# A change to a kernel

A Trainium2 kernel in Tile. Each change is traced through the code before it is run; then its result is given, and at the end why.

## The inputs

From the reference program:

~~~python
kernel_name = 'mk_hybrid_d1_jaxref_r4_695f6b'
~~~

The reference program's inputs, by name, type and shape:

~~~text
L0_attn_a_x: float32 [8, 512, 256]
L0_attn_a_Wp1: float32 [256, 256]
L0_attn_a_bp1: float32 [256]
L0_attn_a_Wp2: float32 [256, 256]
L0_attn_a_bp2: float32 [256]
L0_attn_a_conv_w: float32 [256, 256]
L0_attn_a_conv_b: float32 [256]
L0_attn_a_Wa: float32 [256, 256]
L0_attn_a_ba: float32 [256]
L0_attn_a_Wx: float32 [256, 256]
L0_attn_a_bx: float32 [256]
L0_attn_a_Lam: float32 [256]
L0_attn_a_Wp3: float32 [256, 256]
L0_attn_a_bp3: float32 [256]
L0_attn_b_x_re: float32 [512]
L0_attn_b_x_im: float32 [512]
L0_attn_b_nu_log: float32 [512]
L0_attn_b_theta_log: float32 [512]
L0_attn_b_gamma_log: float32 [512]
L0_attn_b_B_re: float32 [512, 256]
L0_attn_b_B_im: float32 [512, 256]
L0_attn_b_C_re: float32 [256, 512]
L0_attn_b_C_im: float32 [256, 512]
L0_attn_b_D: float32 [256, 256]
L0_ffn_qweights: int32 [6, 256, 256]
L0_ffn_scales: float32 [6, 256, 16]
L0_ffn_biases: float32 [6, 256]
L0_ffn_lora_a: float32 [6, 32, 256]
L0_ffn_lora_b: float32 [6, 256, 32]
L0_ffn_ln_gamma: float32 [3, 256]
L0_ffn_ln_beta: float32 [3, 256]
~~~

## The kernel

This version passes the check below. Lines that stand in the diff are not repeated here, as marked.

~~~python
# ... lines 1 to 3 stand in the diff
import concourse.tile as tile
from concourse import mybir
from concourse._compat import with_exitstack
from concourse.masks import make_identity
F32 = mybir.dt.float32
F32R = mybir.dt.float32r
I32 = mybir.dt.int32
AF = mybir.ActivationFunctionType
ALU = mybir.AluOpType
PSUM = bass.MemoryType.PSUM
P = 128
D = 256
NCH = 8
# ... lines 17 to 22 stand in the diff
        "x_re", "x_im", "theta", "nu", "gam"]
VW = [2] * 19 + [4] * 5
VOFF = dict(zip(VECS, np.cumsum([0] + VW[:-1]).tolist()))
VN = sum(VW)
INV_2PI = 0x28be60db9391054a7f09d5f47d4d377036d8a5664f10e4107f9458eaf7aef158
# ... lines 28 to 72 stand in the diff
    def col(name, j, n=1):
# ... lines 74 to 102 stand in the diff
        wtiles(name)
        split(WH[name], WL[name], src, eng_h, eng_l)
    def weight_half(name, k, src):
        if name not in WH:
            wtiles(name)
        A.activation(WH[name][:, k, :], src, AF.Copy)
        V.tensor_tensor(WL[name][:, k, :], src, WH[name][:, k, :], ALU.subtract)
# ... lines 110 to 118 stand in the diff
    V.memset(ones_f, 1.0 / D)
    eps_t = ctile([P, 1], F32, "eps")
    V.memset(eps_t, EPS)
    CE = [1.9875691500E-4, 1.3981999507E-3, 8.3334519073E-3, 4.1665795894E-2, 1.6666665459E-1, 5.0000001201E-1]
# ... lines 123 to 135 stand in the diff
        V.tensor_tensor(g, r, v, ALU.is_gt)
        eng.tensor_tensor(o, r, g, ALU.subtract)
        return o
    def pow2(k, n, eng):
        t = sm(n, I32)
        eng.tensor_scalar(t, k, 127.0, 8388608.0, ALU.add, ALU.mult)
        return t.bitcast(F32)
    def exp_cols(src, n, eng):
        x = sm(n)
        eng.tensor_scalar(x, src, -87.0, 88.0, ALU.max, ALU.min)
        v = sm(n)
        eng.tensor_scalar(v, x, LOG2E, 0.5, ALU.mult, ALU.add)
        k = sfloor(v, n, eng)
        r = sm(n)
        V.scalar_tensor_tensor(r, k, -LN2A, x, ALU.mult, ALU.add)
        r2 = sm(n)
        V.scalar_tensor_tensor(r2, k, -LN2B, r, ALU.mult, ALU.add)
        z = sm(n)
        eng.tensor_tensor(z, r2, r2, ALU.mult)
        y = sm(n)
        eng.tensor_scalar(y, r2, CE[0], CE[1], ALU.mult, ALU.add)
        for c in CE[2:]:
            t = sm(n)
            eng.tensor_tensor(t, y, r2, ALU.mult)
            y = sm(n)
            eng.tensor_scalar(y, t, c, 1.0, ALU.add, ALU.mult)
        t = sm(n)
        eng.tensor_tensor(t, y, z, ALU.mult)
        u = sm(n)
        eng.tensor_tensor(u, t, r2, ALU.add)
        p = pow2(k, n, eng)
        o = sm(n)
        V.scalar_tensor_tensor(o, u, 1.0, p, ALU.add, ALU.mult)
        return o
    def exp_cols_fma(src, n, eng):
        def fma(a, b, c):
            o = sm(n)
            for j in range(n):
                A.activation(o[:, j:j + 1], a[:, j:j + 1], AF.Identity,
                             scale=b[:, j:j + 1] if not isinstance(b, float) else b,
                             bias=c[:, j:j + 1])
            return o
        def cst(v):
            t = sm(n)
            eng.memset(t, v)
            return t
        x = sm(n)
        eng.tensor_scalar(x, src, -87.0, 88.0, ALU.max, ALU.min)
        v = fma(x, LOG2E, cst(0.5))
        k = sfloor(v, n, eng)
        r = fma(k, -LN2A, x)
        r = fma(k, -LN2B, r)
        z = sm(n)
        eng.tensor_tensor(z, r, r, ALU.mult)
        y = cst(CE[0])
        for c in CE[1:]:
            y = fma(y, r, cst(c))
        y = fma(y, z, r)
        p = pow2(k, n, eng)
        o = sm(n)
        V.scalar_tensor_tensor(o, y, 1.0, p, ALU.add, ALU.mult)
        return o
    lamv = col("Lam", 0, 2)
    nl = sm(2)
    V.tensor_scalar(nl, lamv, -1.0, 1.0, ALU.mult, ALU.mult)
    na = sm(2)
    V.tensor_tensor(na, nl, lamv, ALU.min)
    ex = exp_cols(na, 2, V)
    den = sm(2)
    V.tensor_scalar(den, ex, 2.0, 1.0, ALU.add, ALU.mult)
    rden = sm(2)
    V.reciprocal(rden, den)
    sq_ = sm(2)
    V.tensor_tensor(sq_, ex, rden, ALU.mult)
    s2 = sm(2)
    V.tensor_tensor(s2, sq_, sq_, ALU.mult)
    acc = sm(2)
    V.memset(acc, 1.0 / 17)
    for d in (15, 13, 11, 9, 7, 5, 3, 1):
        t = sm(2)
        V.tensor_tensor(t, acc, s2, ALU.mult)
        acc = sm(2)
        V.tensor_scalar(acc, t, 1.0 / d, 1.0, ALU.add, ALU.mult)
    lp = sm(2)
    V.scalar_tensor_tensor(lp, acc, 2.0, sq_, ALU.mult, ALU.mult)
    sp = sm(2)
    V.scalar_tensor_tensor(sp, nl, 0.0, lp, ALU.max, ALU.add)
    kk = ctile([P, 2], F32, "kk")
    V.tensor_scalar(kk, sp, -4.0, 1.0, ALU.mult, ALU.mult)
    hba = ctile([P, 4], F32, "hba")
    V.tensor_scalar(hba, col("ba", 0, 4), 0.5, 1.0, ALU.mult, ALU.mult)
# ... lines 227 to 235 stand in the diff
        ps = vbank()
        for h in range(2):
            T.matmul(ps[:, :D], wp2[:, h, mt * P:(mt + 1) * P], cwt[:, h, :], start=h == 0, stop=h == 1)
        weight_half("p2c", mt, ps[:, :D])
        ps = vbank()
        for h in range(2):
            T.matmul(ps[:, :1], cwt[:, h, mt * P:(mt + 1) * P], col("bp2", h), start=h == 0, stop=h == 1)
        V.tensor_tensor(bc[:, mt:mt + 1], ps[:, :1], col("conv_b", mt), ALU.add)
    weight("a", load_w(w_a[2]))
    weight("x", load_w(w_a[3]))
    w3 = load_w(w_a[4])
    w3h = stile()
# ... lines 248 to 331 stand in the diff
    def ffn_weight(l):
        q = load_w(q_t[l], dt=I32)
        scb = load_w(sc[l])
        lab = load_w(la[l], (32, 2, D))
        lat, lbt = lab[:, 0, :], lab[:, 1, :]
        w = stile()
        V.tensor_scalar(w, q, -7.5, 1.0 / 7.5, ALU.add, ALU.mult)
        V.tensor_tensor(w, w, scb, ALU.mult)
        for k in range(2):
            ps = vbank()
            T.matmul(ps[:, :D], lat[:, k * P:(k + 1) * P], lbt, start=True, stop=True)
            V.tensor_tensor(w[:, k, :], w[:, k, :], ps[:, :D], ALU.add)
        if l % 2 == 0:
            m = sm(2)
            V.tensor_reduce(m, w, axis=mybir.AxisListType.X, op=ALU.add)
            V.tensor_scalar(m, m, 1.0 / D, 1.0, ALU.mult, ALU.mult)
            for k in range(2):
                V.tensor_scalar(w[:, k, :], w[:, k, :], m[:, k:k + 1], 1.0, ALU.subtract, ALU.mult)
            ps = vbank()
            for k in range(2):
                T.matmul(ps[:, :1], ones_f, col(f"b{l}", k), start=k == 0, stop=k == 1)
            for k in range(2):
                V.tensor_tensor(cbias[:, l + k:l + k + 1], col(f"b{l}", k), ps[:, :1], ALU.subtract)
        weight(f"f{l}", w)
    def mean_of(s_tile):
        ps = vbank()
# ... lines 358 to 436 stand in the diff
        gam = exp_cols(col("gam", 0, 4), 4, G)
        g2, g2n = sm(4), sm(4)
        G.tensor_scalar(g2, gam, 2.0, 1.0, ALU.mult, ALU.mult)
        G.tensor_scalar(g2n, gam, -2.0, 1.0, ALU.mult, ALU.mult)
        th = exp_cols_fma(col("theta", 0, 4), 4, G)
        r = th
        parts = []
        for e in range(120, -12, -12):
            d_, dm = sm(4), sm(4)
            G.tensor_scalar(dm, r, 2.0 ** -e, MAGIC, ALU.mult, ALU.add)
            G.tensor_scalar(d_, dm, -MAGIC, 1.0, ALU.add, ALU.mult)
            r2 = sm(4)
            V.scalar_tensor_tensor(r2, d_, -(2.0 ** e), r, ALU.mult, ALU.add)
            parts.append((e, d_))
            r = r2
        tot = sm(4)
        G.tensor_scalar(tot, r, 1.0 / (2.0 * np.pi), 1.0, ALU.mult, ALU.mult)
        def frac(v):
            t, o = sm(4), sm(4)
            G.tensor_scalar(t, v, MAGIC, -MAGIC, ALU.add, ALU.add)
            G.tensor_tensor(o, v, t, ALU.subtract)
            return o
        for e, d_ in parts:
            pa, pb, pc = turn_parts(e)
            for p_ in (pc, pb):
                t = sm(4)
                V.scalar_tensor_tensor(t, d_, p_, tot, ALU.mult, ALU.add)
                tot = t
            a_ = sm(4)
            G.tensor_scalar(a_, d_, pa, 1.0, ALU.mult, ALU.mult)
            t = sm(4)
# ... lines 468 to 474 stand in the diff
        V.scalar_tensor_tensor(cs, sh_, -2.0, sh_, ALU.mult, ALU.mult)
        lre, lim = sm(4), sm(4)
        V.scalar_tensor_tensor(lre, cs, 1.0, mod, ALU.add, ALU.mult)
        G.tensor_tensor(lim, sn, mod, ALU.mult)
        xr, xi = col("x_re", 0, 4), col("x_im", 0, 4)
        def mul(a, b):
            t = sm(4)
            G.tensor_tensor(t, a, b, ALU.mult)
            return t
        cre, cim = sm(4), sm(4)
        G.tensor_tensor(cre, mul(lre, xr), mul(lim, xi), ALU.subtract)
        G.tensor_tensor(cim, mul(lre, xi), mul(lim, xr), ALU.add)
# ... lines 487 to 494 stand in the diff
        for i, cc, gg in ((0, cre2, g2), (1, cim2, g2n)):
            for j in range(2):
                bn, ct = load_w(b_nat[i][:, 2 * j:2 * j + 2]), load_w(bc_t[i][:, 2 * j:2 * j + 2])
                for h in range(2):
                    for jb in range(2):
                        T.matmul(acc_c[jb][:, :1], ct[:, h, jb * P:(jb + 1) * P], cc[:, 2 * j + h:2 * j + h + 1], start=n == 0, stop=n == 7)
                    G.tensor_scalar(ct[:, h, :], ct[:, h, :], gg[:, 2 * j + h:2 * j + h + 1], 1.0, ALU.mult, ALU.mult)
                    for ib in range(2):
                        T.matmul(acc_m[ib][:, :D], bn[:, h, ib * P:(ib + 1) * P], ct[:, h, :], start=n == 0, stop=n == 7)
                    n += 1
        for jb in range(2):
            V.tensor_copy(cb[:, jb:jb + 1], acc_c[jb][:, :1])
        for ib in range(2):
            V.tensor_tensor(dt_[:, ib, :], dt_[:, ib, :], acc_m[ib][:, :D], ALU.add)
        weight("m", dt_)
    def exp_neg(v):
# ... lines 511 to 547 stand in the diff
    a = {k: np.asarray(v) for k, v in inputs.items()}
    def get(block, name):
        return a[f"L0_{block}_{name}"]
    def rows(w):
        return w.reshape(-1, P, w.shape[-1]).transpose(1, 0, 2)
    def cols(v):
        return v.reshape(-1, P).T
    x = get("attn_a", "x")
    bias, gamma, beta = get("ffn", "biases"), get("ffn", "ln_gamma"), get("ffn", "ln_beta")
    parts = {n: get("attn_a", n) for n in ("bp1", "bp2", "conv_b", "ba", "bx", "Lam", "bp3")}
    parts.update({f"b{i}": bias[i] for i in range(6)})
    parts.update({f"g{i}": gamma[i] for i in range(3)})
    parts.update({f"e{i}": beta[i] for i in range(3)})
    parts.update({"x_re": get("attn_b", "x_re"), "x_im": get("attn_b", "x_im"), "theta": get("attn_b", "theta_log"),
                  "nu": get("attn_b", "nu_log"), "gam": get("attn_b", "gamma_log")})
    ins = {
        "x_tok": x.reshape(NCH, 4, P, D).transpose(0, 2, 1, 3),
        "x_cm": x.reshape(NCH, TOK, 2, P).transpose(0, 3, 2, 1),
        "w_a": np.stack([rows(get("attn_a", "Wp1").T), rows(get("attn_a", "Wp2")), rows(get("attn_a", "Wa").T),
                         rows(get("attn_a", "Wx").T), rows(get("attn_a", "Wp3").T)]),
        "c_t": rows(get("attn_a", "conv_w").T),
        "q_t": np.stack([rows(w.T) for w in get("ffn", "qweights")]),
        "sc": np.stack([rows(np.repeat(w, 16, axis=1).T) for w in get("ffn", "scales")]),
        "la": np.stack([get("ffn", "lora_a"), get("ffn", "lora_b").transpose(0, 2, 1)], axis=2),
        "b_nat": np.stack([rows(get("attn_b", "B_re")), rows(get("attn_b", "B_im"))]),
        "bc_t": np.stack([rows(get("attn_b", "C_re").T), rows(get("attn_b", "C_im").T)]),
        "d_t": rows(get("attn_b", "D").T),
        "vecs": np.concatenate([cols(parts[n]) for n in VECS], axis=1),
    }
    nc = bacc.Bacc("TRN2", target_bir_lowering=False, num_devices=1)
    arrays = {f"in_{n}": np.ascontiguousarray(v) for n, v in ins.items()}
    args = [nc.dram_tensor(n, v.shape, mybir.dt.from_np(v.dtype), kind="ExternalInput").ap() for n, v in arrays.items()]
    args.append(nc.dram_tensor("out_0", (NCH, P, 2, TOK), F32, kind="ExternalOutput").ap())
    with tile.TileContext(nc) as tc:
        hybrid_kernel(tc, *args)
    r = run_bass_kernel_spmd(nc, [arrays], core_ids=[0])
    y = r.results[0]["out_0"]
    return np.ascontiguousarray(y.transpose(0, 3, 2, 1).reshape(NCH, TOK, D))
~~~

## The check

Each version is built for the chip and then run in the instruction-level simulator with its race detector on. The run must end, and the outputs must be finite and agree with the reference within bounds. A version can fail by a data race, a semaphore race, a deadlock, NaN or inf, wrong values, a read of memory that it has not written, or a refusal by the build. The simulator fills memory that was never written with NaN and refuses most reads of bytes that still belong to an earlier tile. Tile gives a tile its slot at its first write; tiles of one tag take their slots in the order in which the code first writes them, while other ready work may be reordered; a deadlock over slots is found when the kernel is built.

## Change 1, to the kernel above

~~~diff
--- before.py
+++ after.py
@@ -1,3 +1,4 @@
+import heapq
 from contextlib import ExitStack
 import numpy as np
 import concourse.bass as bass
@@ -17,6 +18,13 @@
 TOK = 512
 GRP = 4
 AG = 2
+NY, NW = 4, 2
+RING = {"sm": 64, "hh": 2, "gh": 2, "z": 5, "u4": 4, "t2": 27, "bst": 2, "bmv": 2, "bve": 2, "rq_i": 2, "rq_j": 2, "rq_t": 4, "rq_y": 4}
+TA, TF, TB = 15.0, 5.8, 4.2
+DE, DG, DM = 6.0, 7.0, 10.0
+F0 = NCH * TA + 6
+B0 = F0 + 3 * NCH * TF
+F1 = B0 + NCH * TB
 EPS = 1e-5
 VECS = ["bp1", "bp2", "conv_b", "ba", "bx", "Lam", "bp3",
         "b0", "b1", "b2", "b3", "b4", "b5", "g0", "g1", "g2", "e0", "e1", "e2",
@@ -28,45 +36,254 @@
 def turn_parts(e):
     f = (INV_2PI << e) % (1 << 256)
     return [float(((f >> (256 - 12 * (i + 1))) & 0xFFF) / 2.0 ** (12 * (i + 1))) for i in range(3)]
+class Buf:
+    def __init__(self, pool, tag, slots, shape, dtype, name):
+        self.pool, self.tag, self.slots, self.shape, self.dtype, self.name = pool, tag, slots, tuple(shape), dtype, name
+        self.parts = self.shape[1] if len(self.shape) == 3 else 1
+        self.tile, self.last = None, [None] * self.parts
+        self.readers = [[] for _ in range(self.parts)]
+        self.first, self.users = None, 0
+    def get(self):
+        if self.tile is None:
+            self.tile = self.pool.tile(list(self.shape), self.dtype, tag=self.tag, bufs=self.slots, name=self.name)
+        return self.tile
+class View:
+    def __init__(self, buf, steps=(), shape=None, parts=None, whole=True):
+        self.buf, self.steps, self.whole = buf, steps, whole
+        self.shape = buf.shape if shape is None else shape
+        self.parts = range(buf.parts) if parts is None else parts
+    def __getitem__(self, idx):
+        shape = np.broadcast_to(np.int8(0), self.shape)[idx].shape
+        parts = self.parts
+        if self.whole and self.buf.parts > 1 and isinstance(idx, tuple) and len(idx) > 1:
+            k = idx[1]
+            parts = [k] if isinstance(k, int) else list(range(self.buf.parts))[k]
+        return View(self.buf, self.steps + (lambda a: a[idx],), shape, parts, False)
+    def bitcast(self, dt):
+        return View(self.buf, self.steps + (lambda a: a.bitcast(dt),), self.shape, self.parts, self.whole)
+    def as_shape(self, *free):
+        names = "abc"[:len(self.shape) - 1]
+        new = "xyz"[:len(free)]
+        flat = "p " + " ".join(names) + " -> p (" + " ".join(names) + ")"
+        split = "p (" + " ".join(new) + ") -> p " + " ".join(new)
+        dims = dict(zip(new, free))
+        return View(self.buf, self.steps + (lambda a: a.rearrange(flat).rearrange(split, **dims),),
+                    (self.shape[0],) + free, self.parts, False)
+    def ap(self):
+        a = self.buf.get()
+        for f in self.steps:
+            a = f(a)
+        return a
+class Op:
+    __slots__ = "i eng method args kw dur table phase deps nblock succ allocs frees start end".split()
+class Program:
+    def __init__(self, nc, tc):
+        self.nc, self.tc, self.ops = nc, tc, []
+        self.engines = {"PE": nc.tensor, "ACT": nc.scalar, "DVE": nc.vector, "POOL": nc.gpsimd, "SP": nc.sync}
+        self.phase, self.table = 0, None
+        self.tags = {}
+    def engine(self, name):
+        program = self
+        class Proxy:
+            def __getattr__(self, method):
+                return lambda *a, **k: program.add(name, method, a, k)
+        return Proxy()
+    def add(self, eng, method, args, kw):
+        o = Op()
+        o.i, o.eng, o.method, o.args, o.kw = len(self.ops), eng, method, args, kw
+        o.dur = duration(eng, method, args, kw)
+        o.table = TABLE.get(args[2]) if method == "activation" else None
+        if o.table and o.table != self.table:
+            self.table, self.phase = o.table, self.phase + 1
+        o.phase = self.phase if o.table else None
+        deps, o.allocs = set(), []
+        o.succ, o.frees = [], []
+        views = [v for v in list(args) + list(kw.values()) if isinstance(v, View)]
+        for n, v in enumerate(views):
+            write = v is args[0]
+            b = v.buf
+            if b.first is None:
+                assert write, (method, b.name)
+                b.first = o
+                if b.slots:
+                    o.allocs.append(b)
+            elif b.slots:
+                deps.add(b.first)
+            for p in v.parts:
+                if b.last[p] is not None:
+                    deps.add(b.last[p])
+                if write:
+                    deps.update(b.readers[p])
+        for v in views:
+            for p in v.parts:
+                if v is args[0]:
+                    v.buf.last[p], v.buf.readers[p] = o, []
+                else:
+                    v.buf.readers[p].append(o)
+        for b in {v.buf for v in views}:
+            if b.slots:
+                b.users += 1
+                o.frees.append(b)
+        deps.discard(o)
+        o.deps = deps
+        for d in deps:
+            d.succ.append(o)
+        o.nblock = len(deps)
+        self.ops.append(o)
+    def schedule(self):
+        free_at = {e: 0.0 for e in self.engines}
+        slots, order = {}, {}
+        for o in self.ops:
+            for b in o.allocs:
+                slots.setdefault(b.tag, [0.0] * b.slots)
+                order.setdefault(b.tag, []).append(b)
+        for q in order.values():
+            q.reverse()
+        left, ended = {}, {}
+        phases = {}
+        for o in self.ops:
+            if o.phase is not None:
+                phases[o.phase] = phases.get(o.phase, 0) + 1
+        phase, table, dma = 1, None, 0.0
+        ready = {e: [] for e in self.engines}
+        for o in self.ops:
+            if o.nblock == 0:
+                ready[o.eng].append(o)
+        done = []
+        while len(done) < len(self.ops):
+            best = None
+            for e, q in ready.items():
+                cand, lim = [], None
+                for o in q:
+                    if o.phase is not None and o.phase != phase:
+                        continue
+                    t = free_at[e]
+                    for d in o.deps:
+                        t = max(t, d.end + (SEM if d.eng != e else 0.0))
+                    if o.table and o.table != table:
+                        t += SWITCH
+                    ok = True
+                    for b in o.allocs:
+                        if order[b.tag][-1] is not b or not slots[b.tag]:
+                            ok = False
+                            break
+                        t = max(t, min(slots[b.tag]) + SEM)
+                    if ok:
+                        cand.append((t, o))
+                if not cand:
+                    continue
+                lim = min(t for t, _ in cand) + SLACK[e]
+                t, o = min(((t, o) for t, o in cand if t <= lim), key=lambda x: x[1].i)
+                if best is None or (t, o.i) < (best[0], best[1].i):
+                    best = (t, o)
+            if best is None:
+                import collections
+                rest=[o for o in self.ops if o not in set(done)]
+                for o in rest[:6]: print(len(done), o.i,o.eng,o.method,o.phase,phase,[(b.tag,b.name,order[b.tag][-1].name,len(slots[b.tag])) for b in o.allocs],[ (d.i,d.eng) for d in o.deps if d in rest],[str(v.buf.name) for v in o.args if isinstance(v,View)])
+                print({t:len(v) for t,v in slots.items()})
+                print([b.name+str(b.first.i) for b in left if left[b]>0 and b.tag in('t2','v','y','w')])
+            assert best is not None, "no instruction can go on"
+            t, o = best
+            ready[o.eng].remove(o)
+            o.start, o.end = t, t + o.dur
+            if o.eng == "SP":
+                free_at["SP"] = t + 0.06
+                dma = max(dma, t) + o.dur
+                o.end = dma + 2.0
+            else:
+                free_at[o.eng] = o.end
+            if o.table:
+                table = o.table
+                phases[o.phase] -= 1
+                while phases.get(phase) == 0:
+                    phase += 1
+            for b in o.allocs:
+                order[b.tag].pop()
+                q = slots[b.tag]
+                q.remove(min(q))
+                left[b] = b.users
+            for b in o.frees:
+                left[b] -= 1
+                ended[b] = max(ended.get(b, 0.0), o.end)
+                if left[b] == 0:
+                    slots[b.tag].append(ended[b])
+            for s in o.succ:
+                s.nblock -= 1
+                if s.nblock == 0:
+                    ready[s.eng].append(s)
+            done.append(o)
+        self.time = max(o.end for o in done)
+        return sorted(done, key=lambda o: o.start)
+    def write(self):
+        table = None
+        done = self.schedule()
+        with self.tc.manual_schedule():
+            for o in done:
+                if o.table and o.table != table:
+                    table = o.table
+                    self.nc.scalar.preload_act_table_set(table)
+                args = [a.ap() if isinstance(a, View) else a for a in o.args]
+                kw = {k: a.ap() if isinstance(a, View) else a for k, a in o.kw.items()}
+                getattr(self.engines[o.eng], o.method)(*args, **kw)
+TABLE = {AF.Gelu: "gelu_and_others", AF.Tanh: "gelu_and_others", AF.Exp: "natural_log_exp_and_others",
+         AF.Ln: "natural_log_exp_and_others", AF.Sqrt: "sqrt_and_others", AF.Sin: "trig_and_small"}
+SEM, SWITCH = 0.2, 1.28
+SLACK = {"PE": 0.05, "ACT": 0.1, "DVE": 0.1, "POOL": 0.1, "SP": 0.0}
+def in_psum(v):
+    return isinstance(v, View) and v.buf.tag in ("y", "w", "v")
+def duration(eng, method, args, kw):
+    out = args[0]
+    n = int(np.prod(out.shape[1:]))
+    if eng == "SP":
+        return n * out.shape[0] * 4 / 2.5e5
+    if eng == "PE":
+        if method == "transpose":
+            return 0.213
+        r = args[1].buf.dtype
+        return max(n * (4 if r is F32 else 1) / 2400.0, 0.11) + 0.003
+    psum = any(in_psum(v) for v in list(args) + list(kw.values()))
+    if eng == "ACT":
+        ptrs = sum(isinstance(kw.get(k), View) for k in ("scale", "bias"))
+        return 0.1 + n / 1200.0 + 0.093 * ptrs
+    if eng == "DVE":
+        if method in ("tensor_copy", "tensor_scalar", "tensor_single_scalar") and not psum:
+            return 0.067 + n / 1920.0
+        return 0.067 + n / 960.0
+    if method == "tensor_tensor":
+        return 0.1 + n / 465.0
+    return 0.1 + n / 1000.0
 @with_exitstack
 def hybrid_kernel(ctx: ExitStack, tc: tile.TileContext, x_tok, x_cm, w_a, c_t, q_t, sc, la, b_nat, bc_t, d_t, vecs, out):
     nc = tc.nc
-    V, G, A, T = nc.vector, nc.gpsimd, nc.scalar, nc.tensor
+    prog = Program(nc, tc)
+    V, G, A, T, S = (prog.engine(e) for e in ("DVE", "POOL", "ACT", "PE", "SP"))
     const = ctx.enter_context(tc.tile_pool(name="const", bufs=1))
-    stage = ctx.enter_context(tc.tile_pool(name="stage", bufs=5))
-    pool = {"ring": None}
-    psy = ctx.enter_context(tc.tile_pool(name="psy", bufs=5, space=PSUM))
-    psv = ctx.enter_context(tc.tile_pool(name="psv", bufs=3, space=PSUM))
+    ring = ctx.enter_context(tc.tile_pool(name="ring", bufs=1))
+    psum = ctx.enter_context(tc.tile_pool(name="psum", bufs=1, space=PSUM))
     uid = [0]
     def nm(s):
         uid[0] += 1
         return f"{s}_{uid[0]}"
     def ctile(shape, dt, name):
-        return const.tile(shape, dt, tag=name, name=name)
-    def rtile(tag, bufs, dt=F32, shape=(P, 2, TOK)):
-        return pool["ring"].tile(list(shape), dt, tag=tag, bufs=bufs, name=nm(tag))
+        return View(Buf(const, name, 0, shape, dt, name))
+    def rtile(tag, dt=F32, shape=(P, 2, TOK)):
+        return View(Buf(ring, tag, RING[tag], shape, dt, nm(tag)))
+    def half(dt=F32, shape=(P, TOK)):
+        return rtile("t2", dt, shape)
     def stile(shape=(P, 2, D), dt=F32):
-        return stage.tile(list(shape), dt, tag="stg", name=nm("stg"))
+        return half(dt, shape)
+    def lo_tiles():
+        return [half(F32R), half(F32R)]
+    def bank(tag, bufs):
+        return View(Buf(psum, tag, bufs, (P, TOK), F32, nm(tag)))
     def ybank():
-        return psy.tile([P, TOK], F32, tag="y", name=nm("y"))
+        return bank("y", NY)
+    def wbank():
+        return bank("w", NW)
     def vbank():
-        return psv.tile([P, TOK], F32, tag="v", name=nm("v"))
-    cur = {"mark": None, "ops": [], "set": None}
-    NOSYNC = mybir.DependencyInfo(mybir.DependencyClass.NoSync, mybir.DependencyReason.DATA)
-    def phase(table):
-        if cur["set"] == table:
-            return
-        m = A.preload_act_table_set(table)
-        for o in cur["ops"] + ([cur["mark"]] if cur["mark"] is not None else []):
-            tc.add_manual_dep(m.ins, o.ins.name, NOSYNC, reason="table order")
-        cur.update(mark=m, ops=[], set=table)
+        return bank("v", 8 - NY - NW)
     def act(out_ap, in_ap, func, **kw):
-        i = A.activation(out_ap, in_ap, func, **kw)
-        if func not in (AF.Identity, AF.Copy, AF.Square, AF.Relu):
-            tc.add_manual_dep(i.ins, cur["mark"].ins.name, NOSYNC, reason="table order")
-            cur["ops"].append(i)
-        return i
-    GELU, EXPLN, SQRT = "gelu_and_others", "natural_log_exp_and_others", "sqrt_and_others"
+        A.activation(out_ap, in_ap, func, **kw)
     vec = ctile([P, VN], F32, "vec")
     X = [ctile([P, 2, TOK], F32, f"X{c}") for c in range(NCH)]
     H = [ctile([P, 2, TOK], F32, f"H{c}") for c in range(NCH)]
@@ -74,29 +291,26 @@
         return vec[:, VOFF[name] + j: VOFF[name] + j + n]
     def load_w(src, shape=(P, 2, D), dt=F32):
         t = stile(shape, dt)
-        nc.sync.dma_start(t, src)
+        S.dma_start(t, src)
         return t
-    xt = {}
     def load_x(c):
-        xt[c] = rtile("xt", 2, F32, (P, 4, D))
-        nc.sync.dma_start(xt[c], x_tok[c])
-    attn = ExitStack()
-    pool["ring"] = attn.enter_context(tc.tile_pool(name="attn", bufs=1, reuse_waits="tile"))
+        S.dma_start(X[c].as_shape(4, D), x_tok[c])
     load_x(0)
-    nc.sync.dma_start(vec, vecs)
+    S.dma_start(vec, vecs)
     WH, WL = {}, {}
     def split(dst_h, dst_l, src, eng_h=V, eng_l=G):
         if eng_h is A:
             A.activation(dst_h, src, AF.Copy)
         else:
             eng_h.tensor_copy(dst_h, src)
-        if eng_l is G:
-            G.tensor_tensor(dst_l, src, dst_h, ALU.subtract)
+        if isinstance(dst_l, list):
+            for k, d in enumerate(dst_l):
+                eng_l.tensor_tensor(d, src[:, k, :], dst_h[:, k, :], ALU.subtract)
         else:
-            V.tensor_tensor(dst_l, src, dst_h, ALU.subtract)
+            eng_l.tensor_tensor(dst_l, src, dst_h, ALU.subtract)
     def wtiles(name):
         if name in "p1 p2c a x p3".split():
-            WH[name], WL[name] = rtile(f"wh_{name}", 1, F32R, (P, 2, D)), rtile(f"wl_{name}", 1, F32R, (P, 2, D))
+            WH[name], WL[name] = half(F32R, (P, 2, D)), half(F32R, (P, 2, D))
         else:
             WH[name], WL[name] = ctile([P, 2, D], F32R, f"wh_{name}"), ctile([P, 2, D], F32R, f"wl_{name}")
     def weight(name, src, eng_h=V, eng_l=G):
@@ -110,9 +324,11 @@
     wp1 = load_w(w_a[0])
     wp2 = load_w(w_a[1])
     cwt = load_w(c_t)
-    load_x(1)
+    for c in range(1, NCH):
+        load_x(c)
     ident = ctile([P, P], F32, "ident")
-    make_identity(nc, ident)
+    make_identity(nc, ident.buf.get())
+    ident.buf.first = ident
     ones_r = ctile([P, P], F32R, "ones_r")
     V.memset(ones_r.bitcast(F32), 1.0 / D)
     ones_f = ctile([P, P], F32, "ones_f")
@@ -123,13 +339,9 @@
     LOG2E, LN2A, LN2B = 1.44269504088896341, 0.693359375, -2.12194440e-4
     MAGIC = 12582912.0
     sm_n = [0]
-    SM = 360
-    sm_t = ctile([P, 4 * SM], F32, "small")
     def sm(n, dt=F32):
         sm_n[0] += 1
-        assert sm_n[0] <= SM
-        t = sm_t[:, 4 * sm_n[0] - 4: 4 * sm_n[0] - 4 + n]
-        return t if dt is F32 else t.bitcast(dt)
+        return View(Buf(ring, "sm", RING["sm"], (P, n), dt, nm("sm")))
     def sfloor(v, n, eng):
         r, g, o = sm(n), sm(n), sm(n)
         eng.tensor_scalar(r, v, MAGIC, -MAGIC, ALU.add, ALU.add)
@@ -227,9 +439,9 @@
     def mm3(ps, name, xh, xl, mt):
         sl = slice(mt * P, (mt + 1) * P)
         wh, wl = WH[name], WL[name]
-        seq = [(w, x, k) for k in range(2) for w, x in ((wh, xh), (wl, xh))] + [(wh, xl, k) for k in range(2)]
+        seq = [(w, xh[:, k, :], k) for k in range(2) for w in (wh, wl)] + [(wh, xl[k], k) for k in range(2)]
         for n, (w, x, k) in enumerate(seq):
-            T.matmul(ps, w[:, k, sl], x[:, k, :], start=n == 0, stop=n == len(seq) - 1)
+            T.matmul(ps, w[:, k, sl], x, start=n == 0, stop=n == len(seq) - 1)
     weight("p1", wp1)
     bc = ctile([P, 2], F32, "bc")
     for mt in range(2):
@@ -248,84 +460,88 @@
     V.tensor_scalar(w3h, w3, 0.5, 1.0, ALU.mult, ALU.mult)
     weight("p3", w3h)
     def rsqrt_cols(v, n, eng):
-        sh, y0 = rtile("rq_i", 2, I32, (P, n)), rtile("rq_j", 2, I32, (P, n))
+        sh, y0 = rtile("rq_i", I32, (P, n)), rtile("rq_j", I32, (P, n))
         eng.tensor_single_scalar(sh, v.bitcast(I32), 1, op=ALU.arith_shift_right)
         eng.tensor_scalar(y0, sh, -1.0, 1597463007.0, ALU.mult, ALU.add)
         y = y0.bitcast(F32)
         for i in range(3):
-            t = rtile("rq_t", 4, F32, (P, n))
+            t = rtile("rq_t", F32, (P, n))
             V.scalar_tensor_tensor(t, y, -0.5, y, ALU.mult, ALU.mult)
-            u = rtile("rq_t", 4, F32, (P, n))
+            u = rtile("rq_t", F32, (P, n))
             eng.tensor_tensor(u, t, v, ALU.mult)
-            w = rtile("rq_y", 4, F32, (P, n))
+            w = rtile("rq_y", F32, (P, n))
             V.scalar_tensor_tensor(w, u, 1.5, y, ALU.add, ALU.mult)
             y = w
         return y
-    XC, TR = {}, {}
-    def a_front(c):
-        nc.sync.dma_start(X[c], x_cm[c])
-        t = xt[c]
-        st = rtile("bst", 2, F32, (P, 4, 6))
-        mv = rtile("bmv", 2, F32, (P, 4, 2))
+    def pair_at(c, at):
+        return (c // AG * AG + AG - 1) * TA + at + (c % AG) * 1.0
+    def recurrent(c):
+        t0 = c * TA
+        yield t0 - 8
+        t = X[c].as_shape(4, D)
+        st = rtile("bst", F32, (P, 4, 6))
+        mv = rtile("bmv", F32, (P, 4, 2))
         for s in range(4):
             V.bn_stats(st[:, s, :], t[:, s, :])
             V.bn_aggr(mv[:, s, :], st[:, s, :])
-        ve = rtile("bve", 2, F32, (P, 4))
+        ve = rtile("bve", F32, (P, 4))
         V.tensor_scalar(ve, mv[:, :, 1], EPS, 1.0, ALU.add, ALU.mult)
         rs = rsqrt_cols(ve, 4, V)
         for s in range(4):
             V.tensor_scalar(t[:, s, :], t[:, s, :], mv[:, s, 0:1], rs[:, s:s + 1], ALU.subtract, ALU.mult)
-        xh, xl = rtile("hh", 2, F32R), rtile("hl", 2, F32R)
+        yield t0 - 2
+        xh, xl = rtile("hh", F32R), lo_tiles()
         for k in range(2):
             ps = vbank()
             for s in range(4):
                 T.transpose(ps[:, s * P:(s + 1) * P], t[:, s, k * P:(k + 1) * P], ident)
             A.activation(xh[:, k, :], ps, AF.Copy)
-            V.tensor_tensor(xl[:, k, :], ps, xh[:, k, :], ALU.subtract)
-        if c + 2 < NCH:
-            load_x(c + 2)
+            V.tensor_tensor(xl[k], ps, xh[:, k, :], ALU.subtract)
+        S.dma_start(X[c], x_cm[c])
+        yield t0
+        xc = rtile("z")
+        for mt in range(2):
+            y = ybank()
+            mm3(y, "p2c", xh, xl, mt)
+            A.activation(xc[:, mt, :], y, AF.Relu, bias=bc[:, mt:mt + 1])
+        ch, cl = rtile("gh", F32R), lo_tiles()
+        split(ch, cl, xc, V, G)
+        yield t0 + 2.6
         for mt in range(2):
             y = ybank()
             mm3(y, "p1", xh, xl, mt)
             act(H[c][:, mt, :], y, AF.Gelu, bias=col("bp1", mt))
-        xc = XC[c] = rtile("z", 4)
-        for mt in range(2):
-            y = ybank()
-            mm3(y, "p2c", xh, xl, mt)
-            A.activation(xc[:, mt, :], y, AF.Relu, bias=bc[:, mt:mt + 1])
-        ch, cl = rtile("gh", 2, F32R), rtile("gl", 2, F32R)
-        split(ch, cl, xc, V, G)
-        tr = TR[c] = rtile("tr", 2)
+        yield t0 + 7.8
+        tr = rtile("u4")
         for mt in range(2):
             y = ybank()
             mm3(y, "a", ch, cl, mt)
             act(tr[:, mt, :], y, AF.Tanh, bias=hba[:, mt:mt + 1], scale=0.5)
+        yield t0 + 10.4
         for mt in range(2):
             y = ybank()
             mm3(y, "x", ch, cl, mt)
-            ti = rtile("ti", 1, F32, (P, TOK))
+            ti = half()
             act(ti, y, AF.Tanh, bias=hba[:, 2 + mt:3 + mt], scale=0.5)
             V.scalar_tensor_tensor(xc[:, mt, :], ti, 1.0, xc[:, mt, :], ALU.add, ALU.mult)
-    W_ = {}
-    def a_exp(c):
-        tr = TR[c]
+        yield pair_at(c, 13)
         for mt in range(2):
             act(tr[:, mt, :], tr[:, mt, :], AF.Exp, bias=kk[:, mt:mt + 1], scale=kk[:, mt:mt + 1])
-        w = W_[c] = rtile("w", 2)
+        w = rtile("u4")
         G.tensor_tensor(w, tr, tr, ALU.mult)
         G.tensor_scalar(w, w, 1.0, 0.0, ALU.min, ALU.max)
-    def a_sqrt(c):
-        act(W_[c], W_[c], AF.Sqrt, scale=-1.0, bias=1.0)
-    def a_back(c):
-        xc, tr, w = XC[c], TR[c], W_[c]
+        yield pair_at(c, 15)
+        act(w, w, AF.Sqrt, scale=-1.0, bias=1.0)
         V.tensor_tensor(xc, xc, w, ALU.mult)
         for mt in range(2):
             V.tensor_tensor_scan(w[:, mt, :], tr[:, mt, :], xc[:, mt, :], 0.0, ALU.mult, ALU.add)
+        yield pair_at(c, 15) + (c % AG) * TA + 7
         V.tensor_tensor(xc, H[c], w, ALU.mult)
-        mh, ml = rtile("gh", 2, F32R), rtile("gl", 2, F32R)
+        mh, ml = rtile("gh", F32R), lo_tiles()
         split(mh, ml, xc, V, G)
+        yield pair_at(c, 15) + (c % AG) * TA + 10
         for mt in range(2):
-            y = ybank()
+            y = wbank()
             mm3(y, "p3", mh, ml, mt)
             V.scalar_tensor_tensor(X[c][:, mt, :], y, col("bp3", mt), X[c][:, mt, :], ALU.add, ALU.add)
     cbias = ctile([P, 6], F32, "cbias")
@@ -358,79 +574,82 @@
         T.matmul(ps, ones_f, s_tile, start=True, stop=True)
         return ps
     def var_of(sq):
-        s = rtile("s", 2, F32, (P, TOK))
+        s = half()
         G.tensor_tensor(s, sq[:, 0, :], sq[:, 1, :], ALU.add)
-        sh, sl = rtile("sh", 2, F32R, (P, TOK)), rtile("sl", 2, F32R, (P, TOK))
+        sh, sl = half(F32R), half(F32R)
         split(sh, sl, s, V, V)
+        return sh, sl
+    def rstd_of(parts):
+        sh, sl = parts
         ps = vbank()
         T.matmul(ps, ones_r, sh, start=True, stop=False)
         T.matmul(ps, ones_r, sl, start=False, stop=True)
-        return ps
-    def rstd_of(ps):
-        l = rtile("rs", 3, F32, (P, TOK))
+        l = half()
         act(l, ps, AF.Ln, bias=eps_t)
         act(l, l, AF.Exp, scale=-0.5)
         return l
     def norm_front(c):
-        s = rtile("s", 2, F32, (P, TOK))
+        s = half()
         G.tensor_tensor(s, X[c][:, 0, :], X[c][:, 1, :], ALU.add)
         ps = mean_of(s)
         for k in range(2):
             V.tensor_tensor(H[c][:, k, :], X[c][:, k, :], ps, ALU.subtract)
-        sq = rtile("sq", 2)
+        sq = rtile("u4")
         A.activation(sq, H[c], AF.Square)
         return var_of(sq)
     def norm_back(c, ps):
         r = rstd_of(ps)
         for k in range(2):
             V.tensor_tensor(H[c][:, k, :], H[c][:, k, :], r, ALU.mult)
-        hh, hl = rtile("hh", 3, F32R), rtile("hl", 3, F32R)
+    def h_split(c):
+        hh, hl = rtile("hh", F32R), lo_tiles()
         split(hh, hl, H[c], A, G)
         return hh, hl
-    Z = {}
-    def f_first(c, blk):
-        if blk == 0:
-            hh, hl = norm_back(c, norm_front(c))
-        else:
-            hh, hl = rtile("hh", 3, F32R), rtile("hl", 3, F32R)
-            split(hh, hl, H[c], A, G)
-        sq = rtile("sq", 2)
-        z = Z[c] = rtile("z", 6)
-        ys = []
-        for mt in range(2):
-            y = ybank()
-            mm3(y, f"f{2 * blk}", hh, hl, mt)
-            A.activation(sq[:, mt, :], y, AF.Square, bias=cbias[:, 2 * blk + mt:2 * blk + mt + 1])
-            ys.append(y)
-        r = rstd_of(var_of(sq))
-        for mt in range(2):
-            V.scalar_tensor_tensor(z[:, mt, :], ys[mt], cbias[:, 2 * blk + mt:2 * blk + mt + 1], r, ALU.add, ALU.mult)
-    def f_second(c, blk):
-        z = Z.pop(c)
-        for mt in range(2):
-            act(z[:, mt, :], z[:, mt, :], AF.Gelu, scale=col(f"g{blk}", mt), bias=col(f"e{blk}", mt))
-        gh, gl = rtile("gh", 3, F32R), rtile("gl", 3, F32R)
-        split(gh, gl, z, V, V)
-        dst = H[c]
-        if blk == 2:
-            G.tensor_tensor(X[c], H[c], X[c], ALU.add)
-            dst = X[c]
-        for mt in range(2):
-            y = ybank()
-            mm3(y, f"f{2 * blk + 1}", gh, gl, mt)
-            V.scalar_tensor_tensor(dst[:, mt, :], y, col(f"b{2 * blk + 1}", mt), dst[:, mt, :], ALU.add, ALU.add)
-    groups = [range(g * GRP, (g + 1) * GRP) for g in range(NCH // GRP)]
-    def ffn(last):
+    def g_at(t0, n):
+        k = n % GRP
+        return t0 + (GRP - 1 - k) * TF + DG + k * 1.1
+    def ffn(c, start, last):
         for blk in range(3):
-            for g in groups:
-                phase(EXPLN)
-                for c in g:
-                    f_first(c, blk)
-                phase(GELU)
-                for c in g:
-                    f_second(c, blk)
-                    if last and blk == 2:
-                        nc.sync.dma_start(out[c], X[c])
+            n = blk * NCH + c
+            t0 = start + n * TF
+            if blk == 0:
+                yield t0 - 14
+                ps = norm_front(c)
+                yield t0 - 6
+                norm_back(c, ps)
+            yield t0 - 4
+            hh, hl = h_split(c)
+            yield t0
+            sq = rtile("u4")
+            ys = []
+            for mt in range(2):
+                y = ybank()
+                mm3(y, f"f{2 * blk}", hh, hl, mt)
+                A.activation(sq[:, mt, :], y, AF.Square, bias=cbias[:, 2 * blk + mt:2 * blk + mt + 1])
+                ys.append(y)
+            ps = var_of(sq)
+            yield t0 + DE
+            r = rstd_of(ps)
+            z = rtile("z")
+            for mt in range(2):
+                V.scalar_tensor_tensor(z[:, mt, :], ys[mt], cbias[:, 2 * blk + mt:2 * blk + mt + 1], r, ALU.add, ALU.mult)
+            yield g_at(t0, n)
+            for mt in range(2):
+                act(z[:, mt, :], z[:, mt, :], AF.Gelu, scale=col(f"g{blk}", mt), bias=col(f"e{blk}", mt))
+            yield t0 + (GRP - 1) * TF + DM - 3
+            gh, gl = rtile("gh", F32R), lo_tiles()
+            split(gh, gl, z, V, V)
+            dst = H[c]
+            if blk == 2:
+                G.tensor_tensor(X[c], H[c], X[c], ALU.add)
+                dst = X[c]
+            yield t0 + (GRP - 1) * TF + DM
+            for mt in range(2):
+                y = wbank()
+                mm3(y, f"f{2 * blk + 1}", gh, gl, mt)
+                V.scalar_tensor_tensor(dst[:, mt, :], y, col(f"b{2 * blk + 1}", mt), dst[:, mt, :], ALU.add, ALU.add)
+        if last:
+            S.dma_start(out[c], X[c])
     cb = ctile([P, 2], F32, "cb")
     def lru_prep():
         mod = exp_cols(exp_neg(exp_cols(col("nu", 0, 4), 4, G)), 4, G)
@@ -468,7 +687,6 @@
             G.tensor_tensor(t, frac(a_), tot, ALU.add)
             tot = frac(t)
         sn, sh_ = sm(4), sm(4)
-        phase("trig_and_small")
         act(sn, tot, AF.Sin, scale=2.0 * np.pi)
         act(sh_, tot, AF.Sin, scale=np.pi)
         cs = sm(4)
@@ -487,8 +705,8 @@
         cre2, cim2 = sm(4), sm(4)
         G.tensor_scalar(cre2, cre, 2.0, 1.0, ALU.mult, ALU.mult)
         G.tensor_scalar(cim2, cim, -2.0, 1.0, ALU.mult, ALU.mult)
-        dt_ = rtile("dt", 1, F32, (P, 2, D))
-        nc.sync.dma_start(dt_, d_t)
+        dt_ = stile()
+        S.dma_start(dt_, d_t)
         acc_c = [vbank(), vbank()]
         acc_m = [ybank(), ybank()]
         n = 0
@@ -511,37 +729,42 @@
         t = sm(4)
         G.tensor_scalar(t, v, -1.0, 1.0, ALU.mult, ALU.mult)
         return t
-    def lru():
-        for g in groups:
-            phase(EXPLN)
-            for c in g:
-                hh, hl = norm_back(c, norm_front(c))
-                for mt in range(2):
-                    y = ybank()
-                    mm3(y, "m", hh, hl, mt)
-                    V.scalar_tensor_tensor(X[c][:, mt, :], y, cb[:, mt:mt + 1], X[c][:, mt, :], ALU.add, ALU.add)
-    for c0 in range(0, NCH, AG):
-        g = range(c0, c0 + AG)
-        phase(GELU)
-        for c in g:
-            a_front(c)
-        phase(EXPLN)
-        for c in g:
-            a_exp(c)
-        phase(SQRT)
-        for c in g:
-            a_sqrt(c)
-        for c in g:
-            a_back(c)
+    def lru(c):
+        t0 = B0 + c * TB
+        yield t0 - 14
+        ps = norm_front(c)
+        yield t0 - 6
+        norm_back(c, ps)
+        yield t0 - 4
+        hh, hl = h_split(c)
+        yield t0
+        for mt in range(2):
+            y = wbank()
+            mm3(y, "m", hh, hl, mt)
+            V.scalar_tensor_tensor(X[c][:, mt, :], y, cb[:, mt:mt + 1], X[c][:, mt, :], ALU.add, ALU.add)
+    def prep():
         for l in range(6):
-            if l * NCH // 6 in g:
-                ffn_weight(l)
-    lru_prep()
-    attn.close()
-    pool["ring"] = ctx.enter_context(tc.tile_pool(name="ffn", bufs=1, reuse_waits="tile"))
-    ffn(False)
-    lru()
-    ffn(True)
+            yield 6 + l * 14
+            ffn_weight(l)
+        yield 90
+        lru_prep()
+    def chunk(c):
+        yield from recurrent(c)
+        yield from ffn(c, F0, False)
+        yield from lru(c)
+        yield from ffn(c, F1, True)
+    def run(programs):
+        heap = [(next(p), i) for i, p in enumerate(programs)]
+        heapq.heapify(heap)
+        while heap:
+            t, i = heapq.heappop(heap)
+            try:
+                heapq.heappush(heap, (next(programs[i]), i))
+            except StopIteration:
+                pass
+    run([chunk(c) for c in range(NCH)] + [prep()])
+    prog.write()
+    print("predicted", prog.time)
 def kernel(**inputs):
     import concourse.bacc as bacc
     from concourse.bass_utils import run_bass_kernel_spmd
~~~

### Trace

1. Hunks in order.
- `import heapq`; `NY, NW = 4, 2`, `RING` slot counts, virtual times.
- `Buf`, `View`, `Program`: instructions are recorded, list-scheduled in `schedule()`, then emitted under `manual_schedule()`; table phases.
- One `ring` pool and one `psum` pool; PSUM tags "y" 4, "w" 2, "v" `8 - NY - NW` = 2; `stile` and `lo_tiles` move to tag "t2" (27 slots).
- `load_x` writes `X[c].as_shape(4, D)`; attention weights move to "t2".
- All `load_x` up front; `make_identity` on the raw tile.
- `sm` becomes a 64-slot ring.
- `mm3` takes `xl[k]`.
- `recurrent`, `ffn`, `lru`, `prep` become generators merged by `run`.
- `dt_ = stile()`.

2. The scheduler's slot rule. An op starts only if `order[b.tag][-1] is b` and `slots[b.tag]` is not empty; a slot returns when `left[b] == 0`. First writes of a tag go strictly in recorded order. The build stops at `assert best is not None` if some buffer needs a slot whose holders all have a user that depends on it. Each ring is tested for that.

3. PSUM. 4 + 2 + 2 = 8 banks of `(P, TOK)` fp32, 2 KiB each. In `lru_prep`, `acc_c = [vbank(), vbank()]` takes both "v" slots and `acc_m` two of four "y". `lru_prep` is recorded in one piece, with no `vbank()` between, and earlier "v" tiles are consumed within their own segment, so both slots come free.

4. SBUF per partition, KiB. X and H: 16 × 4 = 64. Const weights f0..f5 and m: 14 × 2 = 28. ident, `ones_r`, `ones_f`: 1.5 if `ones_f` is [P, P]; `vec` is 58 columns. Rings: hh 8, gh 8, z 20, u4 16, t2 54 = 106. Small rings: sm 64 × 32 B = 2, the rest under 1. Total about 203, near the ≈208 KiB that the Trainium skill, "SBUF — State Buffer", gives as usable. In bytes: 65536 + 28672 + 1536 + 256 (vec) + 5 × 32 (eps, kk, hba, bc, cbias) + 32 (cb) + 108544 + 2048 + 192 (bst) + 64 + 64 + 64 + 64 + 128 + 128 = 207488, against about 212,800. It fits by about 5,300 B.

5. Tag "t2". Ten attention weight tiles stay through `recurrent(7)`, leaving 17. At set-up: wp1, wp2, cwt, p1 (2), p2c (2), then load/weight triples, with `w3h` besides for p3; the loads free after their last reader. In `lru_prep`: `dt_` plus `bn`, `ct` that free after each j. Around time 90, chunk lows: xl 2, cl 2 to 4, ml 2, ti. Peak stays under 17.

6. Tag "gh", 2 slots, by recorded time. `ch` is written in the `t0` segment, last read at `t0 + 10.4`. `pair_at(c, at)` for c = 0: 15 + at; c = 1: 16 + at. `mh(0)` at 30 + 7 = 37, read at 40. `mh(1)` at 31 + 15 + 7 = 53, read at 56. `ch(2)` lives 30 to 40.4, `ch(3)` 45 to 55.4. At 37: ch2, mh0. At 45: ch3. At 53: ch3, mh1. At 60: ch4. Never three. Last pair: mh6 127 to 130, mh7 143 to 146; F0 = 126, and the first ffn `gh` is at 126 + 17.4 + 7 = 150.4, after both.

7. Tag "u4", 4 slots. tr0 7.8, tr1 22.8, w0 28, w1 29: four live. tr0 ends at 30 (scan), tr1 at 31, w0 at 37, w1 at 53. tr2 at 37.8, tr3 at 52.8: w1, tr2, tr3. w2 58, w3 59. Four again. Last pair: tr6 97.8, tr7 112.8, w6 118, w7 119; `norm_front(0)` at 112 takes `sq` and ends it in the same segment, with w5 (to 113), tr6 live. `norm_front(1)` at 117.8: tr6, tr7, sq. `norm_front(2)` at 123.6: w6, w7, sq. The count stays within four.

8. Tag "z", 5 slots. xc0 0 to 37, xc1 15 to 53, xc2 30 to 67, xc3 45 to 83, xc4 60: three at most. In ffn, z(n) is written at t0 + 6 and last read at t0 + 24.4: 18.4 / 5.8 gives four live, plus xc7 until 143: z0 132, z1 137.8, z2 143.6. Within five.

9. Tags "hh" and "y". `xh` lives t0 − 2 to t0 + 2.6, one per 15; ffn `hh` t0 − 4 to t0. xh7 ends at 107.6, before hh at 122. ffn `ys` live t0 to t0 + 6; with spacing 5.8 two chunks overlap: 4 banks. Chunk n+2 at t0 + 11.6 comes after release at t0 + 6. Exactly four, and "w" serves the second matmuls.

10. Times going backwards? In `ffn` the last yield of blk 0 is t0 + 27.4, the next is t0 + 46.4 − 4. Into `lru(c)`: B0 = 126 + 139.2 = 265.2; chunk 0's blk 2 ends 218.8 + 27.4 = 246.2 < 251.2; chunk 7 ends 259.4 + 27.4 = 286.8 while its lru yield is 280.6, popped at once; order inside the generator holds. Into the first ffn: chunk 7 ends 146, starts 166.6 − 14. Chunk 0's second ffn: F1 = 298.8, `norm_front` at 284.8, after lru 265.2. Weights: f5 at 76, m at 90, recorded before any use.

11. Tag "sm", 64 slots. In `lru_prep`, `mod` lives from the start to `lim`; `g2`, `g2n` longer; `parts` holds 11 `d_` (e = 120 … 0). The model frees any slot, not the oldest, so the live count decides: about 15 plus a handful. In-order first writes follow recorded order, where each value is allocated after its inputs, and the live set stays below 64. `t, o = sm(4), sm(4)` and `d_, dm` are ordered by first write. `fma` writes `o[:, j:j + 1]` for a 2-D buffer, one part, chained.

12. Dependencies of X. `as_shape` keeps both parts with `whole` False, so each token-layout access covers parts 0 and 1. `S.dma_start(X[c], x_cm[c])` depends on the transposes as readers, and is emitted after them; Tile tracks the same tile bytes. `out[c]` is no View, so `X[c]` counts as a read, after the last write. H serves Gelu output until `V.tensor_tensor(xc, H[c], w...)`, before `norm_front` rewrites it.

13. Emission order. `sorted(done, key=start)` is stable, and a dependant starts at or after `d.end`, so program order respects every recorded edge. `v is args[0]` marks writes; in-place ops with a fresh slice record read and write on the same part. `mv[:, :, 1]` and `mv[:, s, 0:1]` map to parts properly. `matmul` with `start=False` counts as a write, chained by `last`. `bn_stats` writes `st[:, s, :]` before `bn_aggr`. `ident.buf.first = ident` only suppresses the assert, since `slots` is 0.

14. Phases. `Sin` opens its own phase at 90, in recorded order; a table op waits only on earlier-recorded ops, whose phases are no later, so no cycle forms. Slot waits also point to earlier-recorded users by steps 5 to 11.

15. Operands. GpSimd touches only SBUF tiles (`src[:, k, :]`, `dst_h[:, k, :]`); DVE ops read one PSUM input. `bufs=0` reaches `const.tile` for const tiles, and `manual_schedule()` is new; what the builder does with either is not printed.

16. Weighing. No ring exceeds its slots in recorded order, space fits, and the arithmetic is unchanged. The riskiest new access is the reload of `X[c]` over the token layout, closed by `deps.update(b.readers[p])` and the sorted emission. The remaining risks are `bufs=0` and Tile's slot release under the manual order. The forecast is a pass.

Verdict before the run: it passes the check (chance of passing: 66 in 100).

### Result

The version deadlocked.

~~~text
DeadlockException: Deadlock detected!
Tile ident_64 (needed by I-65, InstMemset from concourse/masks.py::197) is waiting for a slot of tag 'ident' (without tag= or offset=, a tile's tag is its name) of pool 'const'.
Tile ones_r_73 (needed by I-74, InstMemset from kernel.py::227) is waiting for a slot of tag 'ones_r' (without tag= or offset=, a tile's tag is its name) of pool 'const'.
Tile X0_71 (needed by I-72, InstDMACopy from kernel.py::227) is waiting for a slot of tag 'X0' (without tag= or offset=, a tile's tag is its name) of pool 'const'.
  line 804, in kernel: with tile.TileContext(nc) as tc:
~~~

## Trying a fix

Step 15 found it: `ctile` builds each `Buf` with 0 slots, so `bufs=self.slots` asks pool `const` for zero. `ident_64`, `ones_r_73` and `X0_71` therefore wait at their very first writes, with nobody holding a slot. A repair must request one slot while keeping 0 as the recorder's untracked mark.

~~~diff
--- before.py
+++ after.py
@@ -46,5 +46,5 @@
     def get(self):
         if self.tile is None:
-            self.tile = self.pool.tile(list(self.shape), self.dtype, tag=self.tag, bufs=self.slots, name=self.name)
+            self.tile = self.pool.tile(list(self.shape), self.dtype, tag=self.tag, bufs=self.slots or 1, name=self.name)
         return self.tile
 class View:
~~~

Every constant tag, `X0` to `X7` and `H0` to `H7` included, now gets the one slot that its one tile needs, and ring tags keep their counts. The constants now take real space: step 4 puts the total at 207488 of about 212,800 bytes, which fits. The deadlock may have hidden a wait in a ring or a race on the reloaded `X[c]`, but the emission follows start times that respect slots and recorded edges, so a pass is likely. Chance of passing: 80 in 100.

The patched version passed the check.

The run confirms the one-line cause: with one slot per constant tag the build ends and the check passes, though the patched version was not run on a chip. The patch cures the fault, adds no order and gives up nothing of the change. "the recorder's untracked mark" is too wide: at 0 the slot accounting and the edge to the buffer's first write (`deps.add(b.first)`) are skipped, while `add` still records the reads and writes of each part. The pass does not prove each count of the forecast.

## Why change 1 failed

The rule is that a tag needs at least one slot, since Tile gives a tile its slot at its first write and with zero slots no release can supply one. It follows from the message and the one-line repair. Before the change, `const.tile(shape, dt, tag=name, name=name)` passed no `bufs`, so the pool's `bufs=1` applied. `schedule()` could not object, because `if b.slots:` keeps these buffers out of `allocs`.

On a chip. The build stops while the instructions are being ordered, so no program exists and nothing reaches a chip.

The trace in hindsight. Step 15 reached the line and left it open: "what the builder does with either is not printed." Step 16 listed `bufs=0` among "the remaining risks" and still forecast a pass. Step 2 says that each ring is tested, but the small rings (`bst`, `bmv`, `bve` and the four `rq_` tags) are only sized in step 4. The slot test was applied to the other ring tags and to PSUM tags; applied to a const tag, with one tile and zero slots, it gives a first write that never starts. The removed `ctile` line marked the argument as new. Step 4 counted one slot per const tile without checking; its layout is that of the patched version. Its "if `ones_f` is [P, P]" was needless, since that shape is printed. `manual_schedule()`, the other open point, stands unchanged in the patched version, which passed.

To carry over. When a wrapper forwards its own slot count to `pool.tile(..., bufs=...)`, evaluate the value for every caller, sentinel values such as 0 included. A tag given `bufs=0` has no slot, and its first write deadlocks the build.
